# A change to a kernel

A Trainium2 kernel in raw Bass. Each change is traced through the code before it is run; then its result is given, and at the end why.

## The inputs

From the reference program:

~~~python
kernel_name = 'mk_lm_tower_d1_tok_ids768_r4_01feb7'
~~~

The reference program's inputs, by name, type and shape:

~~~text
x: int32 [8, 1024]
L0_tok_weight: float32 [50257, 192]
L0_attn_Wq: float32 [192, 192]
L0_attn_Wk: float32 [192, 192]
L0_attn_Wv: float32 [192, 192]
L0_attn_Wo: float32 [192, 192]
L0_ffn_W1_w: float32 [192, 576]
L0_ffn_W1_b: float32 [576]
L0_ffn_W2_w: float32 [192, 192]
L0_ffn_W2_b: float32 [192]
L0_ffn_r_w: float32 [192, 8]
L0_ffn_r_b: float32 [8]
L0_ffn_fc_w: float32 [8, 192, 768]
L0_ffn_fc_b: float32 [8, 768]
L0_ffn_proj_w: float32 [8, 768, 192]
L0_ffn_proj_b: float32 [8, 192]
L0_ffn_ln1_w: float32 [192]
L0_ffn_ln1_b: float32 [192]
L0_ffn_ln2_w: float32 [192]
L0_ffn_ln2_b: float32 [192]
~~~

## The kernel

This version passes the check below. Parts that the changes do not touch are left out, as marked.

~~~python
import concourse.bass as bass
from concourse import mybir
from contextlib import ExitStack
B, N, D = 8, 1024, 192
HEADS, DH = 12, 16
P = 128
GROUP = 4
G = HEADS // GROUP
TT = N // P
HALF = 512
NH = N // HALF
KD = 96
KT = D // KD
# ... lines 14 to 17 left out
E, F = 8, 768
FT = F // P
TOP = 2
PROBS, MAX_BANKS = 3, 3
NEG = -1.0e30
LOWEST = -3.0e38
LN_EPS, GLOBAL_EPS = 1e-5, 1e-12
SCORE_SCALE, CHANNEL_SCALE = DH ** -0.5, N ** -0.5
Q_PARTS = (0, 0, 1, 1, 0, 2)
K_PARTS = (0, 1, 0, 1, 2, 0)
# ... lines 28 to 35 stand in the diff
    return kt // 4 == half
def first_column(half, kt):
    return max(0, P * kt - HALF * half)
# ... lines 39 to 44 left out
    def add(self, kind, **what):
        self.jobs.append((kind, what | {"before": dict(self.count)}))
        self.tally(kind)
        if kind in self.BANKED:
            self.tally(self.BANKED[kind])
# ... lines 50 to 56 left out
    for half in range(NH):
# ... lines 58 to 140 left out
    for half in range(NH):
# ... lines 142 to 162 left out
def channel_pair(last):
    o = Order()
    for u in range(2):
# ... lines 166 to 182 left out
            o.add("ROWS", n=i, u=u)
        for i in range(4):
# ... lines 185 to 190 stand in the diff
    for order, times in parts:
        out.append((times if times > 1 else None, first, order, dict(start)))
        first += times
        for kind, n in order.count.items():
# ... lines 195 to 199 left out
    def __call__(self, kind, what, each=1, more=0):
# ... lines 201 to 213 left out
def build(nc, tok, table, wqk, wv, wo, wk2, wq2, wvT2, w2, r_w, r_b, fc_w, fc_b, pj_w, pj_b, ln, ln_cols, out):
# ... lines 215 to 217 left out
    HEAD = head_order()
    STRETCHES = stretches(HEAD, [(batch_order(True, False), 1), (batch_order(False, False), B - 2),
                                 (batch_order(False, True), 1), (tail_order(), 1)])
    HEAD_2 = channel_head()
    STRETCHES_2 = stretches(HEAD_2, [(channel_pair(False), B // 2 - 1), (channel_pair(True), 1)])
    whole = ExitStack()
    with whole:
        def keep(name, shape, dt):
            return whole.enter_context(nc.sbuf_tensor(name, shape, dt))
        hid = keep("hid", [P, B * TT, D], f32)
        ident = keep("ident", [P, P], f32)
# ... lines 229 to 242 left out
        def wait(eng, sem, value):
            if not isinstance(value, int) or value > 0:
                eng.wait_ge(sem, value)
        attn = ExitStack()
        with attn:
            def sb(name, shape, dt):
                return attn.enter_context(nc.sbuf_tensor(name, shape, dt))
            def pb(name, shape, dt=f32):
                return attn.enter_context(nc.psum_tensor(name, shape, dt))
            def sem(name):
                return attn.enter_context(nc.semaphore(name))
            ids = sb("ids", [P, B * TT], i32)
            wqk_sb = sb("wqk_sb", [KD, G, KT, P], f32)
            wv_sb = sb("wv_sb", [KD, KT, D], f32)
            wo_sb = sb("wo_sb", [P, G, D], f32)
            xT = sb("xT", [KD, KT, N], f32)
            part = [sb(f"part{i}", [P, N], bf16) for i in range(3)]
            fresh = sb("fresh", [P, TT, D], f32)
            rest = sb("rest", [P, 2, HALF], f32)
# ... lines 262 to 274 left out
            on = sb("on", [P, G, N], f32)
            max_ps = pb("max_ps", [P, MAX_BANKS, HALF])
            score_ps = pb("score_ps", [P, 2, HALF])
            o_ps = pb("o_ps", [P, HALF])
            prep_ps = pb("prep_ps", [P, HALF])
# ... lines 280 to 282 left out
            weights_in = sem("weights_in")
            gathered = [sem(f"gathered{b}") for b in range(B)]
            landed = sem("landed")
            const_pool = sem("const_pool")
            const_dve = sem("const_dve")
            stats_done = sem("stats_done")
            rstd_done = sem("rstd_done")
            ln_done = sem("ln_done")
            prep_filled = sem("prep_filled")
            prep_drained = sem("prep_drained")
            part1_done = sem("part1_done")
# ... lines 294 to 313 left out
            def run(eng, work):
# ... lines 315 to 320 stand in the diff
            def _(sp):
                sp.dma_start(ids[:, :], tok).then_inc(ids_in, 16)
                for dst, src in ((wqk_sb, wqk), (wv_sb, wv), (wo_sb, wo)):
                    sp.dma_start(dst[:], src).then_inc(weights_in, 16)
                sp.wait_ge(const_dve, 4)
# ... lines 326 to 340 left out
            def _(pool):
# ... lines 342 to 359 left out
                for m in (ident, identb):
                    pool.affine_select(out=m[:, :], in_=m[:, :], compare_op=ALU.not_equal, fill=1.0, base=0,
                                       pattern=[[-1, P]], channel_multiplier=1).then_inc(const_pool, 1)
                pool.affine_select(out=pick[:, :], in_=pick[:, :], compare_op=ALU.not_equal, fill=1.0, base=-DH,
                                   pattern=[[-32, GROUP]], channel_multiplier=1).then_inc(const_pool, 1)
                pool.affine_select(out=mask[:, HALF - P:HALF], in_=mask[:, HALF - P:HALF], compare_op=ALU.is_ge,
                                   fill=NEG, base=0, pattern=[[-1, P]], channel_multiplier=1).then_inc(const_pool, 1)
                def work(order, before, b):
                    for kind, w in order.jobs:
# ... lines 369 to 377 left out
                            pool.tensor_tensor(part[2][:, c], rest[:, w["half"], :], part[1][:, c], ALU.subtract).then_inc(part3_done, 1)
                        if kind == "SCORE" and diagonal(w["half"], w["kt"]) and w["h"] == GROUP - 1:
                            pool.wait_ge(exp_done, before("SCORE", w, 1, 3))
                            c = first_column(w["half"], w["kt"])
                            tile = prob[:, w["before"].get("BLOCK", 0) % PROBS, :, c:c + P]
                            apart(pool)
                            pool.affine_select(out=tile, in_=tile, compare_op=ALU.is_ge, fill=0.0, base=0,
                                               pattern=[[0, GROUP], [1, P]], channel_multiplier=-1).then_inc(masked, 1)
# ... lines 386 to 397 left out
            def _(act):
                act.sem_inc(exp_done, 2)
                act.sem_inc(o_evacuated, 1)
                act.wait_ge(weights_in, 16 * 3)
                act.wait_ge(const_dve, 4)
                def work(order, before, b):
# ... lines 404 to 414 stand in the diff
                        if kind == "SPREAD":
                            act.wait_ge(side_drained, before("side", w, 1, 1))
                            act.activation(rsum_b[:, :, :, :], rsum[:, :].rearrange("p (t h) -> p t h", h=GROUP)
                                           .unsqueeze(3).to_broadcast([P, 4, GROUP, 32]), ACT.Copy).then_inc(sums_spread, 1)
                        if kind == "SHIFT":
                            wait(act, shifted, before("SHIFT", w, SHIFT_DMAS))
                            act.wait_ge(side_filled, before("side", w, 1, 1))
                            act.activation(shift_row[:, :], side_ps16[0:SHIFT * GROUP, 0:HALF], ACT.Copy).then_inc(side_drained, 1)
# ... lines 423 to 436 left out
            def _(dve):
# ... lines 438 to 449 left out
                def work(order, before, b):
                    for kind, w in late(order.jobs, ("QK", "V", "SUMS", "NORM", "OUT"), 2):
# ... lines 452 to 460 left out
                        if kind == "LN":
                            dve.wait_ge(rstd_done, before("LN", w, 2, 2))
                            for t in range(TT):
                                dve.tensor_scalar(fresh[:, t, :], row(hid, TT * nb + t), mean_var[:, t, 0:1],
                                                  rstd[:, t:t + 1], ALU.subtract, ALU.mult).then_inc(ln_done, 1)
# ... lines 466 to 477 stand in the diff
                            to = maxima[:, w["t"], w["h"], w["c"]:w["c"] + 1]
                            if w["c"] == w["t"] // 4:
                                keys = P * (w["t"] % 4 + 1)
                                apart(dve)
# ... lines 482 to 504 left out
                        if kind == "OUT":
                            dve.wait_ge(side_filled, before("side", w, 1, 1))
                            rows = hid[:, bass.ds(TT * (b - w["late"]) + 2 * w["pair"], 2), :]
# ... lines 508 to 511 left out
            def _(pe):
                pe.sem_inc(value_done, PROBS)
                pe.wait_ge(const_pool, 9)
                pe.wait_ge(const_dve, 4)
                pe.wait_ge(weights_in, 16 * 3)
                def transpose(out, in_, one):
                    return pe.matmul(out, in_, one, is_transpose=True, start=True, stop=True)
                def work(order, before, b):
                    for kind, w in order.jobs:
# ... lines 521 to 543 stand in the diff
                        if kind == "MAX":
# ... lines 545 to 597 left out
                            ins.then_inc(side_filled, 1)
# ... lines 599 to 604 stand in the diff
                return channel.enter_context(nc.sbuf_tensor(name, shape, dt))
            def pb(name, shape):
                return channel.enter_context(nc.psum_tensor(name, shape, f32))
            def sem(name):
                return channel.enter_context(nc.semaphore(name))
# ... lines 610 to 614 left out
            xT = sb("xT2", [KD + 1, 2, KT, N])
# ... lines 616 to 624 left out
            attend = sb("attend", [KD, KT, KD])
# ... lines 626 to 631 stand in the diff
            rows_ps = pb("rows_ps", [P, 2, HALF])
            out_ps = pb("out_ps", [P, 2, HALF])
            weights_in = sem("weights2_in")
            const_pool = sem("const2_pool")
            const_dve = sem("const2_dve")
            stats_done = sem("stats2a_done")
            rstd_done = sem("rstd2_done")
# ... lines 639 to 651 left out
            rows_out_dve = sem("rows_out_dve")
# ... lines 653 to 658 stand in the diff
                eng.sem_inc(passed[eng], 1)
            def run(eng, work):
                run_stretches(eng, work, HEAD_2, STRETCHES_2)
            def tiles(b, w, t=0):
                return b * (2 * TT) + (TT * w["u"] + t)
# ... lines 664 to 673 left out
            def _(pool):
# ... lines 675 to 677 left out
                pool.affine_select(out=heads, in_=heads, compare_op=ALU.is_ge, fill=NEG, base=0,
                                   pattern=[[0, KT], [-DH, KD // DH], [0, DH]], channel_multiplier=1).then_inc(const_pool, 1)
                pool.wait_ge(const_pool, 2)
                pool.affine_select(out=heads, in_=heads, compare_op=ALU.is_ge, fill=NEG, base=DH - 1,
                                   pattern=[[0, KT], [DH, KD // DH], [0, DH]], channel_multiplier=-1).then_inc(const_pool, 1)
                def work(order, before, b):
                    for kind, w in order.jobs:
                        if kind == "STAT":
                            pool.wait_ge(stats_done, before("STAT", w, 2 * TT, 2 * TT))
                            apart(pool)
# ... lines 688 to 697 stand in the diff
                act.sem_inc(turned_out, 2)
                act.sem_inc(gram_out, 1)
                act.sem_inc(rows_out_act, 2)
                def work(order, before, b):
                    for kind, w in order.jobs:
# ... lines 703 to 713 left out
                        if kind == "ROWS":
                            act.wait_ge(rows_filled, before("ROWS", w, 1, 1))
                            for first, i, r, third, srow in rows_of(w["n"]):
                                if first:
                                    ins = act.activation(third_of(third)[:, :, srow], outputs_of(w, first, i, r), ACT.Copy)
                            ins.then_inc(rows_out_act, 1)
                run(act, work)
# ... lines 721 to 732 stand in the diff
                    for kind, w in order.jobs:
                        if kind == "STAT":
                            for t in range(TT):
                                dve.bn_stats(stat[:, t, :], row(hid, tiles(b, w, t))).then_inc(stats_done, 1)
# ... lines 737 to 740 left out
                        if kind == "LN":
# ... lines 742 to 744 left out
                            for t in range(TT):
                                dve.tensor_scalar(x[:, t, 0:D], row(hid, tiles(b, w, t)), mean_var[:, t, 0:1],
                                                  rstd[:, t:t + 1], ALU.subtract, ALU.mult).then_inc(ln_done, 1)
                        if kind == "MIX":
                            dve.wait_ge(chain_filled, before("MIX", w, 4, 1))
                            for k in range(KT):
                                ins = dve.tensor_copy(mixed[0:TALL[k], k, :], chain_ps[0:TALL[k], D * k:D * (k + 1)])
# ... lines 752 to 757 stand in the diff
                            dve.tensor_reduce(s_top[:, :], s_masked[:, :, :], AX.X, ALU.max).then_inc(soft, 1)
                            dve.wait_ge(soft, before("SCORES", w, 4, 1))
                            dve.tensor_tensor(s_low[:, :, :], s_masked[:, :, :], s_top[:, :].unsqueeze(2).to_broadcast([KD, KT, KD]),
# ... lines 761 to 783 left out
                        if kind == "OUT":
# ... lines 785 to 787 left out
                            rows = nrm[:, bass.ds(tiles(b, w, 2 * w["pair"]), 2), :]
                            dve.tensor_tensor(rows, out_ps[:, w["pair"] % 2, 0:2 * D].rearrange("p (t d) -> p t d", d=D), rows,
                                              ALU.add).then_inc(out_out, 1)
                            dve.wait_ge(out_out, before("OUT", w, 1, 3))
                            for t in range(2):
                                dve.bn_stats(row(row_stats, tiles(b, w, 2 * w["pair"] + t)),
                                             row(nrm, tiles(b, w, 2 * w["pair"] + t))).then_inc(out_stats, 1)
                run(dve, work)
# ... lines 796 to 803 stand in the diff
                    return slice(KD * k, KD * k + TALL[k])
                def work(order, before, b):
                    for kind, w in order.jobs:
# ... lines 807 to 814 left out
                        if kind == "XT":
                            pe.wait_ge(turned_out, before("XT", w, 1, 1))
                            for t in range(4):
                                ins = transpose(xt_ps[0:KD, w["half"], P * t:P * (t + 1)],
                                                x[:, 4 * w["half"] + t, KD * w["k"]:KD * (w["k"] + 1)], ident[:, :])
# ... lines 820 to 825 stand in the diff
                                    ins = pe.matmul(chain_ps[0:TALL[i], D * i:D * (i + 1)], gram[0:TALL[k], k, tile(i)],
# ... lines 827 to 841 left out
                        if kind == "UNITE":
# ... lines 843 to 846 left out
                                                    wvT_sb[:, m, tile(k)], attendT[:, m, :], start=True, stop=True)
# ... lines 848 to 853 stand in the diff
                            pe.wait_ge(rows_out_dve, before("ROWS", w, 1, 1))
# ... lines 855 to 873 left out
        with moe:
            def sb(name, shape, dt=f32):
                return moe.enter_context(nc.sbuf_tensor(name, shape, dt))
            def pb(name, shape):
                return moe.enter_context(nc.psum_tensor(name, shape, f32))
# ... lines 879 to 884 stand in the diff
            split = mybir.dt.float32r
            fc_raw = sb("fc_raw", [P, TOP, 2, F])
            fc_high = sb("fc_high", [P, TOP, 2, F], split)
            fc_low = sb("fc_low", [P, TOP, 2, F], split)
            pj = sb("pj", [P, 2, TOP, FT, D])
            fcb = sb("fcb", [P, 2, TOP, FT])
# ... lines 891 to 897 stand in the diff
            ln_f = sb("ln_f", [KD, 2, KT])
            rw = sb("rw", [KD, KT, E])
            rb = sb("rb", [B, E])
            moments = sb("moments", [P, 2, 2])
            overall = sb("overall", [P, 2, 8])
# ... lines 903 to 915 stand in the diff
            expo = sb("expo", [B, E])
# ... lines 917 to 922 left out
            which_row = sb("which_row", [1, B * TOP], u32)
            gates = sb("gates", [P, B * TOP])
            fc_ps = pb("fc_ps", [P, 4, HALF])
            z_ps = pb("z_ps", [P, 2, HALF])
# ... lines 927 to 933 stand in the diff
            small_act = sem("small_act")
# ... lines 935 to 950 left out
            stats2_done = sem("stats2_done")
# ... lines 952 to 961 stand in the diff
                    self.pair, self.odd = pair, odd
                def times(self, each, more=0):
                    return self.pair * (2 * each) + (self.odd * each + more)
# ... lines 965 to 977 left out
            def _(sp):
                for i in range(4):
                    sp.dma_start(ln_b[:, i, :], ln[i].partition_broadcast(P)).then_inc(consts_in, 16)
                sp.dma_start(ln_f[:, :, :], ln_cols).then_inc(consts_in, 16)
                sp.dma_start(rw[:, :, :], r_w.rearrange("(k p) e -> p k e", p=KD)).then_inc(consts_in, 16)
                sp.dma_start(rb[:, :], r_b.partition_broadcast(B)).then_inc(consts_in, 16)
                sp.wait_ge(small, CHOSEN)
                sp.dma_start(best_row[:, :], best[:, 0:TOP]).then_inc(rows_in, 16)
# ... lines 986 to 999 stand in the diff
                        sp.sem_inc(passed, 1)
                        nxt = Batch(batch.pair, 1) if batch.odd == 0 else Batch(batch.pair + 1, 0)
                        load(nxt, 1 - batch.odd)
# ... lines 1003 to 1019 stand in the diff
                inverse_root(0)
                def work(batch, more):
                    pool.wait_ge(x1_done, batch.times(1, 1))
# ... lines 1023 to 1039 stand in the diff
            @block.scalar
            def _(act):
                act.sem_inc(gelu_done, 4)
                act.wait_ge(small, NEGTOP)
                act.activation(expo[:, :], logits[:, :], ACT.Exp, bias=negtop[:, 0:1], accum_out=total[:, 0:1]).then_inc(small_act, 1)
                def turn(first):
                    for k in range(2):
                        for half in range(NH):
# ... lines 1048 to 1054 stand in the diff
                    for half in range(NH):
                        for i in range(HT):
                            act.wait_ge(fc_filled, batch.times(NH * HT, HT * half + i + 1))
                            act.activation(act_h[:, i, :], fc_ps[:, i % 4, :], ACT.Gelu_apprx_tanh,
                                           bias=fcb[:, batch.odd, i // FT, i % FT:i % FT + 1]).then_inc(gelu_done, 1)
# ... lines 1060 to 1067 left out
            def _(dve):
                dve.sem_inc(z_drained, 2)
                dve.sem_inc(xt_drained, 2)
                def mark(ins, name=None):
                    ins.then_inc(small, 1)
                    count[0] += 1
                    dve.wait_ge(small, count[0])
                    if name:
                        assert count[0] == name, (count[0], name)
                def global_norm(norm, pe_at, variance, negmean):
                    o = overall[:, norm, :]
                    mark(dve.bn_aggr(moments[:, norm, :], stats[:, :, :].rearrange("p r s -> p (r s)")))
                    dve.wait_ge(small_pe, pe_at)
                    mark(dve.tensor_copy(o[:, 0:2], xt_ps[:, norm, 0:2]))
                    mark(dve.tensor_tensor(spread[:, norm, 0:1], moments[:, norm, 0:1], o[:, 0:1], ALU.subtract))
                    mark(dve.tensor_tensor(spread[:, norm, 1:2], spread[:, norm, 0:1], spread[:, norm, 0:1], ALU.mult))
                    dve.wait_ge(small_pe, pe_at + 1)
                    mark(dve.tensor_tensor(o[:, 2:3], xt_ps[:, norm, 4:5], o[:, 1:2], ALU.add))
# ... lines 1086 to 1105 stand in the diff
                mark(dve.reciprocal(rtotal[:, :], total[:, :]))
                mark(dve.tensor_scalar(gate[:, :], expo[:, :], rtotal[:, 0:1], None, ALU.mult))
                mark(dve.max(best[:, :], gate[:, :]))
                mark(dve.max_index(which[:, :], best[:, :], gate[:, :]), CHOSEN)
                def split_low(first, low_at):
# ... lines 1111 to 1114 left out
                    for c in range(TOP):
                        dve.wait_ge(fc_high_done, low_at + (c + 1))
# ... lines 1117 to 1123 stand in the diff
                    dve.tensor_scalar(bias_0[:, :], pjb[:, p, 0, :], gates[:, bass.ds(batch.times(TOP), 1)], None, ALU.mult).then_inc(bias_half, 1)
                    dve.wait_ge(bias_half, batch.times(1, 1))
                    dve.scalar_tensor_tensor(pj_bias[:, p, :], pjb[:, p, 1, :], gates[:, bass.ds(batch.times(TOP, 1), 1)],
                                             bias_0[:, :], ALU.mult, ALU.add).then_inc(bias_done, 1)
                    if more:
                        next_x1(batch.times(1, 1), batch.times(TT, TT), batch.times(1, 1))
                    for half in range(NH):
                        if half == NH - 1 and more:
                            split_low(batch.times(4, 4), batch.times(TOP, TOP))
                        for pair in range(2):
# ... lines 1134 to 1137 left out
                            rows = nrm[:, bass.ds(batch.times(TT, 2 * i), 2), :]
# ... lines 1139 to 1141 left out
                            for t in range(2):
                                r = batch.times(TT, 2 * i + t)
                                dve.bn_stats(stats[:, bass.ds(r, 1), :].rearrange("p a s -> p (a s)"),
                                             nrm[:, bass.ds(r, 1), :].rearrange("p a d -> p (a d)")).then_inc(stats2_done, 1)
                def next_x1(number, first, kept):
# ... lines 1147 to 1149 left out
                    dve.tensor_tensor(x, nrm[:, bass.ds(first, TT), :], a_b[:, :].unsqueeze(1).to_broadcast([P, TT, D]),
                                      ALU.mult).then_inc(x1_half, 1)
# ... lines 1152 to 1163 stand in the diff
                dve.wait_ge(finished, 2 * B)
                for b in range(B):
# ... lines 1166 to 1192 stand in the diff
                ins.then_inc(small_pe, 1)
                pe.wait_ge(rows_in, 32)
                pe.matmul(fc_ps[:, 3, 0:B * TOP], one_row[:, :], best_row[:, :], start=True, stop=True).then_inc(small_pe, 1)
                def turn(x1_at, first):
                    pe.wait_ge(x1_done, x1_at)
                    for k, features in enumerate((slice(0, P), slice(P, D))):
                        for half in range(NH):
# ... lines 1200 to 1202 left out
                            for t in range(4):
                                ins = transpose(turned_x(k, half)[:, P * t:P * (t + 1)], x1[:, 4 * half + t, features], ident[:, :])
# ... lines 1205 to 1211 stand in the diff
                            pe.wait_ge(fc_low_done, batch.times(TOP, TOP))
                        for i in range(HT):
                            pe.wait_ge(gelu_done, batch.times(NH * HT, HT * half + i + 1))
# ... lines 1215 to 1239 left out
def layout(given):
# ... lines 1241 to 1248 left out
    both = np.concatenate([by_group(q), by_group(k)], axis=2)
# ... lines 1250 to 1254 left out
    def tall(w, b):
        rows = np.zeros((KD + 1, KT, w.shape[1]), w.dtype)
        rows[:KD] = w.reshape(KT, KD, -1).transpose(1, 0, 2)
        rows[KD, 1] = b
# ... lines 1259 to 1288 left out
~~~

## The check

Each version is built for the chip and then run in the instruction-level simulator with its race detector on. The run must end, and the outputs must be finite and agree with the reference within bounds. A version can fail by a data race, a semaphore race, a deadlock, NaN or inf, wrong values, a read of memory that it has not written, or a refusal by the build. The simulator fills memory that was never written with NaN and refuses most reads of bytes that still belong to an earlier tile. The race detector takes semaphore waits and drains, with what follows from them, as order. Queue order serves between TensorE's matmuls and transposes, except in the row-tile case below; on another engine it does not order a compute instruction's write after an earlier compute instruction's read, whatever the distance. It also counts as data races, when nothing orders them, two engines on one PSUM bank and 32-partition quadrant, reads included; two matmuls from different row tiles of one tiling mode into one bank and quadrant; and two Pool instructions in which different Q7 cores both read or both write the same 16 partitions, the cores being counted from each operand's start partition. A wait on an engine's compute instruction covers its earlier compute instructions. Most reads of SBUF or PSUM bytes last written under another tensor's name are refused, padding included.

## Change 1, to the kernel above

~~~diff
--- before.py
+++ after.py
@@ -28,8 +28,8 @@
 TALL = (KD, KD + 1)
 THIRD = D // 3
 MOMENTS, VARIANCE = 1, 6
-YSUM, XMEAN, NEGTOP, CHOSEN, GATES = 13, 15, 17, 21, 22
-MOMENTS_2, VARIANCE_2, ADDEND = 23, 28, 31
+XMEAN, NEGTOP, CHOSEN, GATES = 14, 16, 20, 21
+MOMENTS_2, VARIANCE_2, ADDEND = 22, 27, 30
 def key_tiles(half):
     return range(4 * (half + 1))
 def diagonal(half, kt):
@@ -185,6 +185,7 @@
             o.add("OUT", pair=i, u=u)
             if norm and i == 1:
                 o.add("LN", u=u + 2)
+        o.add("FOLD", u=u)
     return o
 def stretches(head, parts):
     out, start, first = [], dict(head.count), 0
@@ -315,6 +316,9 @@
                 run_stretches(eng, work, HEAD, STRETCHES)
             def apart(eng):
                 eng.sem_inc(passed[eng], 1)
+            def prep_bank(order, w):
+                other = order is HEAD and w["before"].get("prep", 0) % 2
+                return score_ps[:, 1, :] if other else prep_ps[:, :]
             def half_of(w):
                 return slice(HALF * w["half"], HALF * (w["half"] + 1))
             @block.sync
@@ -404,11 +408,11 @@
                     for kind, w in late(order.jobs, ("XT", "QK", "SHIFT", "EVAC"), 1):
                         if kind == "XT":
                             act.wait_ge(prep_filled, before("prep", w, 1, 1))
-                            act.activation(xT[:, w["k"], half_of(w)], prep_ps[0:KD, :], ACT.Copy).then_inc(prep_drained, 1)
+                            act.activation(xT[:, w["k"], half_of(w)], prep_bank(order, w)[0:KD, :], ACT.Copy).then_inc(prep_drained, 1)
                         if kind == "QK":
                             wait(act, stacked, before("STACK", w, STACK_DMAS))
                             act.wait_ge(prep_filled, before("prep", w, 1, 1))
-                            act.activation(part[0][:, half_of(w)], prep_ps[:, :], ACT.Copy).then_inc(part1_done, 1)
+                            act.activation(part[0][:, half_of(w)], prep_bank(order, w), ACT.Copy).then_inc(part1_done, 1)
                         if kind == "PART":
                             act.wait_ge(prep_drained, before("prep", w, 1, 1))
                             act.activation(part[1][:, half_of(w)], rest[:, w["half"], :], ACT.Copy).then_inc(part2_done, 1)
@@ -466,12 +470,12 @@
                         if kind == "QK":
                             dve.wait_ge(part1_done, before("QK", w, 1, 1))
                             wait(dve, part3_done, before("QK", w, 1, -1))
-                            dve.tensor_tensor(rest[:, w["half"], :], prep_ps[:, :], part[0][:, half_of(w)],
+                            dve.tensor_tensor(rest[:, w["half"], :], prep_bank(order, w), part[0][:, half_of(w)],
                                               ALU.subtract).then_inc(prep_drained, 1)
                         if kind == "V":
                             dve.wait_ge(prep_filled, before("prep", w, 1, 1))
                             dve.tensor_copy(v[:, w["g"], :, :, 0:DH],
-                                            prep_ps[:, :].rearrange("p (t h d) -> p t h d", h=GROUP, d=DH)).then_inc(prep_drained, 1)
+                                            prep_bank(order, w).rearrange("p (t h d) -> p t h d", h=GROUP, d=DH)).then_inc(prep_drained, 1)
                         if kind == "MAX":
                             dve.wait_ge(max_filled, before("MAX", w, 1, 1))
                             n = w["before"].get("MAX", 0)
@@ -521,23 +525,23 @@
                         if kind in ("XT", "QK", "V"):
                             if kind == "XT" and w["k"] == 0 and w["half"] == 0:
                                 pe.wait_ge(ln_done, before("LN", w, TT))
-                            pe.wait_ge(prep_drained, before("prep", w, 1, 1))
+                            wait(pe, prep_drained, before("prep", w, 1, 0 if order is HEAD else 1))
                         if kind in ("SHIFT", "SUMS", "NORM", "OUT"):
                             pe.wait_ge(side_drained, before("side", w, 1, 1))
                         if kind == "XT":
                             for t in range(4):
-                                ins = transpose(prep_ps[0:KD, P * t:P * (t + 1)],
+                                ins = transpose(prep_bank(order, w)[0:KD, P * t:P * (t + 1)],
                                                 fresh[:, 4 * w["half"] + t, KD * w["k"]:KD * (w["k"] + 1)], ident[:, :])
                             ins.then_inc(prep_filled, 1)
                         if kind == "QK":
                             for k in range(KT):
-                                ins = pe.matmul(prep_ps[:, :], wqk_sb[:, w["g"], k, :],
+                                ins = pe.matmul(prep_bank(order, w), wqk_sb[:, w["g"], k, :],
                                                 xT[:, k, half_of(w)], start=k == 0, stop=k == KT - 1)
                             ins.then_inc(prep_filled, 1)
                         if kind == "V":
                             for t in range(TT):
                                 for k in range(KT):
-                                    ins = pe.matmul(prep_ps[:, 64 * t:64 * (t + 1)], xT[:, k, P * t:P * (t + 1)],
+                                    ins = pe.matmul(prep_bank(order, w)[:, 64 * t:64 * (t + 1)], xT[:, k, P * t:P * (t + 1)],
                                                     wv_sb[:, k, 64 * w["g"]:64 * (w["g"] + 1)],
                                                     start=k == 0, stop=k == KT - 1)
                             ins.then_inc(prep_filled, 1)
@@ -599,6 +603,8 @@
                 run(pe, work)
         nrm = keep("nrm", [P, B * TT, D], f32)
         row_stats = keep("row_stats", [P, B * TT, nc.vector.BN_STATS_DIM], f32)
+        act_h = keep("act_h", [P, TOP * FT, HALF], f32)
+        y_sums = act_h[:, 0:B // 2, :].rearrange("p i n -> p (i n)")[:, 0:B * D].rearrange("p (b d) -> p b d", d=D)
         channel = ExitStack()
         with channel:
             def sb(name, shape, dt=f32):
@@ -626,6 +632,8 @@
             attendT = sb("attendT", [KD, KT, KD])
             united = sb("united", [KD + 1, KT, D])
             rowsT = sb("rowsT", [P, 2, 64, 16])
+            fold_4 = sb("fold_4", [P, 4, D])
+            fold_2 = sb("fold_2", [P, 2, D])
             xt_ps = pb("xt2_ps", [P, 2, HALF])
             gram_ps = pb("gram_ps", [P, HALF])
             chain_ps = pb("chain_ps", [P, HALF])
@@ -653,6 +661,7 @@
             out_filled = sem("out_filled")
             out_out = sem("out_out")
             out_stats = sem("out_stats")
+            folded = sem("folded")
             passed = {eng: sem(f"passed2_{name}") for name, eng in (("vector", nc.vector), ("gpsimd", nc.gpsimd))}
             block = channel.enter_context(nc.Block())
             def apart(eng):
@@ -688,10 +697,25 @@
                             pool.tensor_scalar(rstd[:, :], mean_var[:, :, 1], LN_EPS, None, ALU.add).then_inc(rstd_done, 1)
                             pool.wait_ge(rstd_done, before("STAT", w, 2, 1))
                             pool.tensor_tensor(rstd[:, :], rstd[:, :], minus_half[:, :], ALU.pow).then_inc(rstd_done, 1)
+                            if order is HEAD_2 and w["u"] == 0:
+                                pool.wait_ge(rstd_done, 2)
+                                pool.memset(xT[KD:KD + 1, :, :, :], 1.0).then_inc(const_pool, 1)
+                                pool.wait_ge(const_pool, 4)
+                                pool.memset(rowsT[THIRD:THIRD + 1, 1, :, :], 1.0).then_inc(const_pool, 1)
+                                pool.wait_ge(const_pool, 5)
                         if kind == "LN":
                             pool.wait_ge(ln_done, before("LN", w, TT, TT))
                             apart(pool)
                             pool.tensor_copy(nrm[:, bass.ds(tiles(b, w), TT), :], x[:, :, 0:D]).then_inc(kept, 1)
+                        if kind == "FOLD":
+                            pool.wait_ge(out_out, before("OUT", w, 1, 2))
+                            pool.tensor_tensor(fold_4[:, :, :], nrm[:, bass.ds(tiles(b, w), 4), :],
+                                               nrm[:, bass.ds(tiles(b, w, 4), 4), :], ALU.add).then_inc(folded, 1)
+                            pool.wait_ge(folded, before("FOLD", w, 3, 1))
+                            pool.tensor_tensor(fold_2[:, :, :], fold_4[:, 0:2, :], fold_4[:, 2:4, :], ALU.add).then_inc(folded, 1)
+                            pool.wait_ge(folded, before("FOLD", w, 3, 2))
+                            pool.tensor_tensor(y_sums[:, bass.ds(b * 2 + w["u"], 1), :].rearrange("p a d -> p (a d)"),
+                                               fold_2[:, 0, :], fold_2[:, 1, :], ALU.add).then_inc(folded, 1)
                 run(pool, work)
             @block.scalar
             def _(act):
@@ -721,12 +745,9 @@
             @block.vector
             def _(dve):
                 dve.memset(x[:, :, D:D + 1], 1.0).then_inc(const_dve, 1)
-                dve.memset(xT[KD:KD + 1, :, :, :], 1.0).then_inc(const_dve, 1)
-                dve.memset(rowsT[THIRD:THIRD + 1, 1, :, :], 1.0).then_inc(const_dve, 1)
                 dve.sem_inc(chain_out, 1)
                 dve.sem_inc(out_out, 2)
                 dve.sem_inc(rows_out_dve, 2)
-                dve.wait_ge(const_pool, 3)
                 def row(t, i):
                     return t[:, bass.ds(i, 1), :].rearrange("p a d -> p (a d)")
                 def work(order, before, b):
@@ -752,6 +773,8 @@
                             ins.then_inc(chain_out, 1)
                         if kind == "SCORES":
                             dve.wait_ge(chain_filled, before("SCORES", w, 4, 2))
+                            dve.wait_ge(const_pool, 3)
+                            apart(dve)
                             s_ps = chain_ps[0:KD, 0:D].rearrange("p (m e) -> p m e", m=KT)
                             dve.tensor_tensor(s_masked[:, :, :], s_ps, blocks[:, :, :], ALU.add).then_inc(chain_out, 1)
                             dve.wait_ge(chain_out, before("SCORES", w, 4, 3))
@@ -796,8 +819,7 @@
                 dve.wait_ge(out_stats, B * TT)
             @block.tensor
             def _(pe):
-                pe.wait_ge(weights_in, 16 * 4)
-                pe.wait_ge(const_dve, 3)
+                pe.wait_ge(const_dve, 1)
                 def transpose(out, in_, one):
                     return pe.matmul(out, in_, one, is_transpose=True, start=True, stop=True)
                 def tile(k):
@@ -820,6 +842,7 @@
                             ins.then_inc(turned, 1)
                         if kind == "MIX":
                             pe.wait_ge(gram_out, before("MIX", w, KT, KT + 1))
+                            pe.wait_ge(weights_in, 16 * 4)
                             pe.wait_ge(chain_out, before("MIX", w, 4, 1))
                             for i in range(KT):
                                 for k in range(KT):
@@ -848,6 +871,7 @@
                             ins.then_inc(chain_filled, 1)
                         if kind == "ROWS":
                             if w["n"] == 0:
+                                pe.wait_ge(const_pool, 5)
                                 pe.wait_ge(chain_out, before("UNITE", w, 4, 1))
                                 pe.wait_ge(turned_out, before("UNITE", w, 4, 2))
                             pe.wait_ge(rows_out_act, before("ROWS", w, 1, 1))
@@ -879,6 +903,7 @@
             def sem(name):
                 return moe.enter_context(nc.semaphore(name))
             ROWS = B * TT
+            POOL_ROWS = 5
             stats = row_stats
             COUNT = B * N * D
             HT = TOP * FT
@@ -891,7 +916,6 @@
             pjb = sb("pjb", [P, 2, TOP, D])
             pj_bias = sb("pj_bias", [P, 2, D])
             bias_0 = sb("bias_0", [P, D])
-            act_h = sb("act_h", [P, HT, HALF])
             x1 = sb("x1", [P, TT, D])
             x1T = sb("x1T", [P, 3, N], split)
             ln_b = sb("ln_b", [P, 4, D])
@@ -903,13 +927,11 @@
             spread = sb("spread", [P, 2, 2])
             average = sb("average", [P, P])
             one_row = sb("one_row", [1, P])
-            batch_row = sb("batch_row", [P, B, B])
             a_b = sb("a_b", [P, D])
             c_b = sb("c_b", [P, D])
             a_f = sb("a_f", [KD, KT])
             a_n = sb("a_n", [KD, KT])
             c_f = sb("c_f", [KD, KT])
-            ysum = sb("ysum", [B, D])
             xmean = sb("xmean", [KD, KT, B])
             logits = sb("logits", [B, E])
             negtop = sb("negtop", [B, 1])
@@ -927,7 +949,8 @@
             xt_ps = pb("xt_ps", [P, 2, HALF])
             consts_in = sem("consts_in")
             const_done = sem("const_done")
-            weights_in = [sem("weights_even"), sem("weights_odd")]
+            fc_in = [sem("fc_in_even"), sem("fc_in_odd")]
+            pj_in = [sem("pj_in_even"), sem("pj_in_odd")]
             small = sem("small")
             small_pe = sem("small_pe")
             small_pool = sem("small_pool")
@@ -952,10 +975,11 @@
             finished = sem("finished")
             final_1 = sem("final_1")
             final_2 = sem("final_2")
+            final_3 = sem("final_3")
             written = sem("written")
             passed = sem("passed")
             passed_pe = sem("passed_pe")
-            LOADS = 16 * 6 * TOP
+            FC_LOADS, PJ_LOADS = 16 * 4 * TOP, 16 * 2 * TOP
             block = moe.enter_context(nc.Block())
             class Batch:
                 def __init__(self, pair, odd):
@@ -986,14 +1010,16 @@
                 sp.dma_start(which_row[:, :], which[:, 0:TOP]).then_inc(rows_in, 16)
                 sp.wait_ge(rows_in, 32)
                 def load(batch, parity):
-                    for c in range(TOP):
-                        e = sp.value_load(which_row[0:1, bass.ds(batch.times(TOP, c), 1)], min_val=0, max_val=E - 1)
+                    chosen = [sp.value_load(which_row[0:1, bass.ds(batch.times(TOP, c), 1)], min_val=0, max_val=E - 1)
+                              for c in range(TOP)]
+                    for c, e in enumerate(chosen):
                         for rows, k, features in ((slice(0, P), 0, slice(0, P)), (slice(0, THIRD), 1, slice(P, D)),
                                                   (slice(THIRD, P), 1, slice(P, D))):
-                            sp.dma_start(fc_raw[rows, c, k, :], fc_w[bass.ds(e, 1), features, :].rearrange("a p f -> p (a f)")).then_inc(weights_in[parity], 16)
-                        sp.dma_start(pj[:, parity, c, :, :], pj_w[bass.ds(e, 1), :, :].rearrange("a (t p) d -> p (a t) d", p=P)).then_inc(weights_in[parity], 16)
-                        sp.dma_start(fcb[:, parity, c, :], fc_b[bass.ds(e, 1), :, :].rearrange("a p t -> p (a t)")).then_inc(weights_in[parity], 16)
-                        sp.dma_start(pjb[:, parity, c, :], pj_b[bass.ds(e, 1), :].rearrange("a d -> (a d)").partition_broadcast(P)).then_inc(weights_in[parity], 16)
+                            sp.dma_start(fc_raw[rows, c, k, :], fc_w[bass.ds(e, 1), features, :].rearrange("a p f -> p (a f)")).then_inc(fc_in[parity], 16)
+                        sp.dma_start(fcb[:, parity, c, :], fc_b[bass.ds(e, 1), :, :].rearrange("a p t -> p (a t)")).then_inc(fc_in[parity], 16)
+                    for c, e in enumerate(chosen):
+                        sp.dma_start(pj[:, parity, c, :, :], pj_w[bass.ds(e, 1), :, :].rearrange("a (t p) d -> p (a t) d", p=P)).then_inc(pj_in[parity], 16)
+                        sp.dma_start(pjb[:, parity, c, :], pj_b[bass.ds(e, 1), :].rearrange("a d -> (a d)").partition_broadcast(P)).then_inc(pj_in[parity], 16)
                 def work(batch, more):
                     if more:
                         sp.wait_ge(bias_done, batch.times(1, 1))
@@ -1003,17 +1029,16 @@
                 load(Batch(0, 0), 0)
                 by_batch(sp, work)
                 for b in range(B):
-                    sp.wait_ge(final_2, b + 1)
+                    if b < POOL_ROWS:
+                        sp.wait_ge(final_2, b + 1)
+                    else:
+                        sp.wait_ge(final_3, b + 1 - POOL_ROWS)
                     sp.dma_start(out[b].rearrange("(t p) d -> p t d", p=P), nrm[:, TT * b:TT * (b + 1), :]).then_inc(written, 16)
                 sp.wait_ge(written, 16 * B)
             @block.gpsimd
             def _(pool):
                 pool.memset(average[:, :], 1.0 / P).then_inc(const_done, 1)
                 pool.memset(one_row[:, :], 1.0).then_inc(const_done, 1)
-                pool.memset(batch_row[:, :, :], 0.0).then_inc(const_done, 1)
-                pool.wait_ge(const_done, 3)
-                pool.affine_select(out=batch_row[:, :, :], in_=batch_row[:, :, :], compare_op=ALU.not_equal, fill=1.0,
-                                   base=0, pattern=[[1, B], [-1, B]], channel_multiplier=0).then_inc(const_done, 1)
                 def inverse_root(norm):
                     pool.tensor_tensor(overall[:, norm, 4:5], overall[:, norm, 3:4], minus_half[:, 0:1], ALU.pow).then_inc(small_pool, 1)
                 pool.wait_ge(small, VARIANCE)
@@ -1023,17 +1048,17 @@
                     pool.wait_ge(bias_done, batch.times(1, 1))
                     pool.tensor_tensor(nrm[:, bass.ds(batch.times(TT), TT), :], x1[:, :, :],
                                        pj_bias[:, batch.odd, :].unsqueeze(1).to_broadcast([P, TT, D]), ALU.add).then_inc(x1_kept, 1)
+                    rows = hid[:, bass.ds(batch.times(TT), TT), :]
+                    pool.tensor_tensor(rows, rows, ln_b[:, 3, :].unsqueeze(1).to_broadcast([P, TT, D]), ALU.add).then_inc(finished, 1)
                     pool.wait_ge(stats2_done, batch.times(TT, TT))
                     rows = nrm[:, bass.ds(batch.times(TT), TT), :]
                     pool.tensor_tensor(rows, rows, ln_b[:, 2, :].unsqueeze(1).to_broadcast([P, TT, D]), ALU.mult).then_inc(finished, 1)
-                    rows = hid[:, bass.ds(batch.times(TT), TT), :]
-                    pool.tensor_tensor(rows, rows, ln_b[:, 3, :].unsqueeze(1).to_broadcast([P, TT, D]), ALU.add).then_inc(finished, 1)
                 pool.wait_ge(consts_in, 16 * 7)
                 by_batch(pool, work)
                 pool.wait_ge(small, VARIANCE_2)
                 inverse_root(1)
                 pool.wait_ge(small, ADDEND)
-                for b in range(B):
+                for b in range(POOL_ROWS):
                     pool.wait_ge(final_1, b + 1)
                     rows = nrm[:, TT * b:TT * (b + 1), :]
                     pool.tensor_tensor(rows, rows, c_b[:, :].unsqueeze(1).to_broadcast([P, TT, D]), ALU.add).then_inc(final_2, 1)
@@ -1048,7 +1073,7 @@
                             act.wait_ge(xt_filled, first + (NH * k + half + 1))
                             act.activation(high_x(k, half), turned_x(k, half), ACT.Copy).then_inc(xt_high, 1)
                 def split_high(pair, parity):
-                    act.wait_ge(weights_in[parity], pair * LOADS + LOADS)
+                    act.wait_ge(fc_in[parity], pair * FC_LOADS + FC_LOADS)
                     for c in range(TOP):
                         act.activation(fc_high[:, c, :, :], fc_raw[:, c, :, :], ACT.Copy).then_inc(fc_high_done, 1)
                 def work(batch, more):
@@ -1086,20 +1111,19 @@
                     mark(dve.tensor_scalar(o[:, 3:4], o[:, 2:3], COUNT / (COUNT - 1.0), GLOBAL_EPS, ALU.mult, ALU.add), variance)
                     mark(dve.tensor_scalar(o[:, 5:6], o[:, 0:1], -1.0, None, ALU.mult), negmean)
                     dve.wait_ge(small_pool, norm + 1)
+                global_norm(0, 1, VARIANCE, VARIANCE + 1)
                 dve.wait_ge(consts_in, 16 * 7)
-                global_norm(0, 2, VARIANCE, VARIANCE + 1)
                 o = overall[:, 0, :]
                 mark(dve.tensor_scalar(a_b[:, :], ln_b[:, 0, :], o[:, 4:5], None, ALU.mult))
                 mark(dve.scalar_tensor_tensor(c_b[:, :], a_b[:, :], o[:, 5:6], ln_b[:, 1, :], ALU.mult, ALU.add))
                 mark(dve.tensor_scalar(a_f[:, :], ln_f[:, 0, :], o[0:KD, 4:5], None, ALU.mult))
                 mark(dve.scalar_tensor_tensor(c_f[:, :], a_f[:, :], o[0:KD, 5:6], ln_f[:, 1, :], ALU.mult, ALU.add))
-                mark(dve.tensor_scalar(a_n[:, :], a_f[:, :], 1.0 / N, None, ALU.mult))
-                mark(dve.tensor_copy(ysum[:, :], fc_ps[0:B, 0, 0:D]), YSUM)
-                dve.wait_ge(small_pe, 4)
+                mark(dve.tensor_scalar(a_n[:, :], a_f[:, :], P / N, None, ALU.mult))
+                dve.wait_ge(small_pe, 3)
                 for k in range(KT):
                     mark(dve.tensor_scalar(xmean[:, k, :], fc_ps[0:KD, 1, B * k:B * (k + 1)], a_n[:, k:k + 1], c_f[:, k:k + 1],
                                            ALU.mult, ALU.add), XMEAN - KT + 1 + k)
-                dve.wait_ge(small_pe, 5)
+                dve.wait_ge(small_pe, 4)
                 mark(dve.tensor_tensor(logits[:, :], fc_ps[0:B, 2, 0:E], rb[:, :], ALU.add))
                 mark(dve.tensor_reduce(negtop[:, 0:1], logits[:, :], AX.X, ALU.max, negate=True), NEGTOP)
                 dve.wait_ge(small_act, 1)
@@ -1117,7 +1141,7 @@
                         dve.tensor_tensor(fc_low[:, c, :, :], fc_raw[:, c, :, :], fc_high[:, c, :, :], ALU.subtract).then_inc(fc_low_done, 1)
                 def work(batch, more):
                     p = batch.odd
-                    dve.wait_ge(weights_in[p], batch.pair * LOADS + LOADS)
+                    dve.wait_ge(pj_in[p], batch.pair * PJ_LOADS + PJ_LOADS)
                     for c in range(TOP):
                         g = gates[:, bass.ds(batch.times(TOP, c), 1)]
                         dve.tensor_scalar(pj[:, p, c, :, :], pj[:, p, c, :, :], g, None, ALU.mult).then_inc(scaled, 1)
@@ -1152,12 +1176,12 @@
                     dve.wait_ge(x1_half, number + 1)
                     dve.tensor_tensor(x, x, c_b[:, :].unsqueeze(1).to_broadcast([P, TT, D]), ALU.add).then_inc(x1_done, 1)
                 next_x1(0, 0, None)
-                dve.wait_ge(small_pe, 6)
+                dve.wait_ge(small_pe, 5)
                 mark(dve.tensor_copy(gates[:, :], fc_ps[:, 3, 0:B * TOP]), GATES)
                 split_low(0, 0)
                 by_batch(dve, work)
                 dve.wait_ge(stats2_done, ROWS)
-                global_norm(1, 7, VARIANCE_2, VARIANCE_2 + 1)
+                global_norm(1, 6, VARIANCE_2, VARIANCE_2 + 1)
                 o = overall[:, 1, :]
                 mark(dve.tensor_scalar(a_b[:, :], ln_b[:, 2, :], o[:, 4:5], None, ALU.mult))
                 mark(dve.tensor_scalar(c_b[:, :], a_b[:, :], o[:, 5:6], None, ALU.mult), ADDEND)
@@ -1166,27 +1190,27 @@
                     rows = slice(TT * b, TT * (b + 1))
                     dve.scalar_tensor_tensor(nrm[:, rows, :], nrm[:, rows, :], o[:, 4:5], hid[:, rows, :],
                                              ALU.mult, ALU.add).then_inc(final_1, 1)
+                    if b >= POOL_ROWS:
+                        dve.wait_ge(final_1, b + 1)
+                        dve.tensor_tensor(nrm[:, rows, :], nrm[:, rows, :], c_b[:, :].unsqueeze(1).to_broadcast([P, TT, D]),
+                                          ALU.add).then_inc(final_3, 1)
             @block.tensor
             def _(pe):
                 def transpose(out, in_, one):
                     return pe.matmul(out, in_, one, is_transpose=True, start=True, stop=True)
-                pe.wait_ge(const_done, 4)
-                pe.wait_ge(consts_in, 16 * 7)
-                for b in range(B):
-                    for t in range(TT):
-                        ins = pe.matmul(fc_ps[0:B, 0, 0:D], batch_row[:, b, :], nrm[:, TT * b + t, :],
-                                            start=b == 0 and t == 0, stop=b == B - 1 and t == TT - 1)
-                ins.then_inc(small_pe, 1)
+                pe.wait_ge(const_done, 2)
                 def averages(norm, moments_at):
                     pe.wait_ge(small, moments_at)
                     pe.matmul(xt_ps[:, norm, 0:2], average[:, :], moments[:, norm, :], start=True, stop=True).then_inc(small_pe, 1)
                     pe.wait_ge(small, moments_at + 3)
                     pe.matmul(xt_ps[:, norm, 4:5], average[:, :], spread[:, norm, 1:2], start=True, stop=True).then_inc(small_pe, 1)
                 averages(0, MOMENTS)
-                pe.wait_ge(small, YSUM)
-                for k in range(KT):
-                    ins = transpose(fc_ps[0:KD, 1, B * k:B * (k + 1)], ysum[:, KD * k:KD * (k + 1)], ident[0:B, 0:B])
+                for b in range(B):
+                    for k in range(KT):
+                        ins = pe.matmul(fc_ps[0:KD, 1, B * k + b:B * k + b + 1], y_sums[:, b, KD * k:KD * (k + 1)],
+                                        average[:, 0:1], start=True, stop=True)
                 ins.then_inc(small_pe, 1)
+                pe.wait_ge(consts_in, 16 * 7)
                 pe.wait_ge(small, XMEAN)
                 for k in range(KT):
                     ins = pe.matmul(fc_ps[0:B, 2, 0:E], xmean[:, k, :], rw[:, k, :], start=k == 0, stop=k == KT - 1)
@@ -1205,7 +1229,6 @@
                             ins.then_inc(xt_filled, 1)
                 def work(batch, more):
                     p = batch.odd
-                    pe.wait_ge(weights_in[p], batch.pair * LOADS + LOADS)
                     for half in range(NH):
                         if half == 0:
                             pe.wait_ge(xt_drained, batch.times(4, 6))
~~~

### Trace

**Step 1. Hunks in order.**
- Constants: YSUM goes, later marks drop by one.
- `channel_pair`: a FOLD job per u.
- Attention: `prep_bank` gives odd HEAD prep jobs `score_ps[:, 1, :]`. The ACT, DVE and PE prep accesses use it, and PE waits one less on `prep_drained` in HEAD.
- `act_h` moves to `keep`; `y_sums` is a view of it.
- Channel: `fold_4`, `fold_2`, `folded`. The `xT` and `rowsT` ones rows move from DVE to Pool (`const_pool` 4 and 5). Waits on `const_pool` and `weights_in` move, and PE's wait on `const_dve` drops from 3 to 1.
- MoE: `weights_in` splits into `fc_in` and `pj_in`, and loads are reordered. `batch_row` and `ysum` go. Pool's `hid` add moves up. DVE does the last three batches' final add (`final_3`). PE takes column means from `y_sums`.

**Step 2. Marks on `small`.** `global_norm(0)`: bn_aggr 1, copy 2, subtract 3, mult 4, add 5, variance 6, negmean 7. Then a_b 8, c_b 9, a_f 10, c_f 11, a_n 12, xmean 13 and 14 (XMEAN 14), logits 15, negtop 16, reciprocal 17, gate 18, max 19, max_index 20 (CHOSEN), gates 21, second norm 22 to 28 with variance at 27, a_b 29, c_b 30 (ADDEND). All agree.

`small_pe`: averages 1 and 2, means 3, logits 4, gates 5, second averages 6 and 7. DVE waits 1, 2, 3, 4, 5, then 6 and 7. They match.

**Step 3. Two banks in HEAD.** Outside HEAD, PE waits for n+1 with n preps before, so `prep_drained` must start at 1 (that line is left out). HEAD waits for n, that is n-1 drains: job n-2, the bank's last user, is drained. Job 0 skips its wait.

Can increments of two engines swap? XT drains on ACT. QK drains on DVE only after `part1_done`, which ACT raises after its earlier XT copies. QK and V are both on DVE. So with XT, QK, V in turn, the count names the right drains.

**Step 4. Is `xT` complete when QK reads it?** The old wait also ordered ACT's `xT` write before PE's read. Now the job right after an XT may start with that XT undrained. If the four XT come first (jobs 0 to 3), QK half 0 is job 4: it waits for 4, so XT 0 to 2 are drained. It reads both k of half 0. With half outermost these are jobs 0 and 1; with k outermost, 0 and 2. Either is covered. QK half 1 is job 5 and waits for 5, so all four are drained.

An order of XT, XT, QK per half, or V directly after XT, would leave a race. The body of the HEAD order is left out, so this remains the open risk.

**Step 5. Does SCORE overwrite an odd HEAD prep in `score_ps` bank 1?** SCORE's own wait lines are left out. An odd QK is drained before `rest` feeds parts 2 and 3, and so before the stacked operands. An odd V drains on DVE ahead of the MAX reductions, and SHIFT follows the maxima. The first non-HEAD prep waits for every drain. Nothing printed breaks the order.

**Step 6. Channel constants.** Pool's `heads` selects bring `const_pool` to 3. After the first STAT it waits `rstd_done` 2, memsets `xT` partition 96 (4), waits, memsets `rowsT` partition 64 (5), waits. Start partitions 96 and 64 make other cores touch those partitions, as the Trainium skill warns that consecutive Pool instructions are no barrier between cores; waits stand on both sides.

Reads of the ones rows come in ROWS and OUT, and ROWS n = 0 waits for 5. `blocks` is read in SCORES after `const_pool` 3. Column D of `x` is covered by `const_dve` 1. Weights first matter in MIX, which waits 16 * 4. No STAT waits on PE, so no cycle forms.

**Step 7. FOLD.** OUT counts include this u's four, and `out_out` starts at 2, so n+2 means all four adds landed. Pair b=0, u=0: tiles 0 to 7; u=1: 8 to 15; last, b=3, u=1: 56 to 63 into `y_sums` row 7. `folded` waits 3n+1 and 3n+2 order the fold_4 and fold_2 reads. The next FOLD's fold_2 write follows its own 3n+1, which covers the previous reader. Pool's LN u+2 precedes FOLD u, and DVE needs nothing from FOLD, so no deadlock.

**Step 8. Last FOLD.** Nothing waits on the last `folded`. PE waits `const_done` 2, raised by later Pool instructions, and a wait covers an engine's earlier ones; so `y_sums` is complete. Could an early MoE write hit `fold_2` while it is read? By rough offsets it lies under weight buffers filled after CHOSEN, which follows Pool's `small_pool`. The behaviour at block exit is not printed.

**Step 9. `y_sums` lifetime.** 8 * 192 = 1536 floats fit in 4 * 512. The bytes carry `act_h`'s name for writer and reader. Gelu overwrites them only after `fc_filled`, which PE raises after its reads. `act_h` adds 24 KiB to the channel phase; that total cannot be formed here, and the MoE phase does not grow.

**Step 10. Means.** Each matmul has K = 128, M = 96, N = 1 into column 8k+b of bank 1. `start` clears bits, not data, so the sixteen columns survive. The sum is divided by P, and a_n carries P/N, giving 1/N.

**Step 11. Loads.** fc: four DMAs per expert, 64 * TOP; pj: two, 32 * TOP. ACT's `fc_in` wait covers `fc_raw` and `fcb`; DVE's `pj_in` covers `pj` and `pjb`. PE gets fc weights through `fc_low_done`; for scaled `pj` its wait is in left-out lines and must exist, because DVE writes it in place.

**Step 12. Pool and final.** The `hid` add touches rows nobody else uses before `finished` reaches 2 * B. In the tail, b = 5 to 7: DVE waits `final_1` 6 to 8, adds, raises `final_3` 1 to 3, which SP awaits. Pool keeps b = 0 to 4. Early `global_norm(0)` uses no loaded constant.

**Step 13. Weighing.** No certain fault appears. The riskiest new access is QK's read of `xT` under the shorter wait. `wait(pe, prep_drained, before("prep", w, 1, 0 if order is HEAD else 1))` closes it if HEAD puts all XT first and QK half 0 next. A pass is the forecast, with a data race there as the main alternative.

Verdict before the run: it passes the check (chance of passing: 69 in 100).

### Result

The version passed the check.

## Why change 1 passed

A near version failed with a data race:

~~~text
RaceCondition: Serialization hazard (Pool instruction with Q7 core 6 writing SBUF partitions 96-111 then Pool instruction with Q7 core 0 writing SBUF partitions 96-111): the earlier instruction is Pool instruction #339 and engine Pool is only synchronized with Pool instructions through #338 when the current instruction issues; two Q7 cores both reading, or both writing, the same 16 SBUF partitions at the same time can corrupt data and hang the Pool engine (seen on trn2 hardware). Make the Pool engine wait for the earlier instruction's completion before it issues the current one.
Earlier instruction:
[cut]
~~~

From that version to this one:

~~~diff
--- before.py
+++ after.py
@@ -699,6 +699,9 @@
                             pool.tensor_tensor(rstd[:, :], rstd[:, :], minus_half[:, :], ALU.pow).then_inc(rstd_done, 1)
                             if order is HEAD_2 and w["u"] == 0:
+                                pool.wait_ge(rstd_done, 2)
                                 pool.memset(xT[KD:KD + 1, :, :, :], 1.0).then_inc(const_pool, 1)
+                                pool.wait_ge(const_pool, 4)
                                 pool.memset(rowsT[THIRD:THIRD + 1, 1, :, :], 1.0).then_inc(const_pool, 1)
+                                pool.wait_ge(const_pool, 5)
                         if kind == "LN":
                             pool.wait_ge(ln_done, before("LN", w, TT, TT))
~~~

The change moves two ones-row fills from DVE to Pool, among Pool instructions that start at partition 0. The risk is two Q7 cores on the same 16 partitions. Cores are counted from the operand's start partition, a settled fact that the message bears out.

In `pool.tensor_tensor(rstd[:, :], ..., ALU.pow)`, starting at 0, core 6 writes partitions 96-111. `pool.memset(xT[KD:KD + 1, :, :, :], 1.0)` starts at KD = 96, so core 0 writes there. The near version issued it straight after the pow. Its message names core 6, then core 0, on 96-111, with Pool synchronised only through #338: likely #338 is the add that `before("STAT", w, 2, 1)` covers, #339 the pow, and the next the `xT` memset.

`pool.wait_ge(rstd_done, 2)` closes that pair: the add raises 1 and the pow 2. The `rowsT` memset starts at THIRD = 64, so core 0 writes 64-79, where the pow used core 4; the same wait covers it. `pool.wait_ge(const_pool, 5)` completes both fills before later Pool work: the `heads` selects end at 3, the memsets at 4 and 5. What each `const_pool` wait prevents alone is not run. The Trainium skill warns that consecutive Pool instructions are no barrier between cores; the write-write rule comes from the message.

On a chip. No chip run of this version is shown, and a pass in the simulator leaves that open.

The trace in hindsight. The forecast was right. Step 6 decided it: it saw that starts 96 and 64 shift the cores, and that "waits stand on both sides", and it listed the wait for `rstd_done` 2, though without naming the pow as the neighbour. Step 13 ranked QK's read of `xT` above this place; the near version's run points to the Pool fills.

Steps 3 to 5 rested on left-out lines (the `prep_drained` start, the HEAD order, SCORE's waits), as did the scaled `pj` wait in step 11. Step 8's placement "By rough offsets" was a guess. The pass settles these doubts for the simulator, and that step 9's growth of 24 KiB fits.

To carry over. When a one-partition fill at a non-zero start moves onto Pool, count the Q7 cores from its start partition, and check that a Pool wait completes the neighbouring Pool instructions on those 16 partitions both before and after it.
